# A change to a kernel

A Trainium2 kernel in raw Bass. Each change is traced through the code before it is run; then its result is given, and at the end why.

## The inputs

The reference program's inputs, by name, type and shape:

~~~text
x: float32 [6250, 256]
src: int32 [106250]
dst: int32 [106250]
edge_weight: float32 [106250]
L0_gnn_weight: float32 [256, 256]
L0_gnn_bias: float32 [256]
L1_gnn_W: float32 [256, 256]
L1_gnn_b: float32 [256]
L1_gnn_mag_w: float32 [1, 256]
L1_gnn_mag_b: float32 [1]
L1_gnn_attn_w: float32 [1, 512]
L2_gnn_W: float32 [256, 256]
L2_gnn_a: float32 [1, 512]
L3_gnn_w_neigh: float32 [256, 256]
L3_gnn_w_self: float32 [256, 256]
L3_gnn_b_self: float32 [256]
~~~

## The kernel

This version passes the check below. Parts that the changes do not touch are left out, as marked.

~~~python
import struct
from contextlib import ExitStack
import concourse.bass as bass
from concourse import mybir
P = 128
F32 = mybir.dt.float32
BF16 = mybir.dt.bfloat16
I32 = mybir.dt.int32
ALU = mybir.AluOpType
ACT = mybir.ActivationFunctionType
AX = mybir.AxisListType
N, D, E = 6250, 256, 106250
NB = -(-N // P)
# ... lines 14 to 16 left out
W = D + 3
AUX, AUX2, AUX3 = D, D + 1, D + 2
# ... lines 19 to 21 left out
LT = -(-(E - N) // P)
S = 840
SH = S // 2
assert S_REAL == LT + NB - 1 and (E - 1 - TAIL) // P < S_REAL <= S
UN = 7
# ... lines 27 to 29 left out
SLOTS = 40
# ... lines 31 to 38 left out
BIG = 2e30
LATE = 16
HALVES = ((0, 28), (28, NB))
BY_DVE = 5
# ... lines 43 to 48 stand in the diff
S0 = 832
NG0 = S0 // GR0
SLOTS0 = 3 * GR0
B0 = GR0 // 2
# ... lines 53 to 55 left out
assert S0 % GR0 == 0 and S_REAL <= S0 <= S and SLOTS0 * W <= NB * D and 4 * OWN <= SLOTS
# ... lines 57 to 62 left out
MIN_NORM, LN_EPS = 1e-15, 1e-5
TINY, LEAST = 1e-8, 1e-16
CLIP = 0.99999988079071044921875
MAX_BALL = 1.0 - 1e-5
LAYERS = 4
def gnn_program(nc, x, src, dst, edge_weight, w0, bias0, w1, b1, mag_w, mag_b, attn_w, w2, a2,
                w_neigh, w_self, b_self, out):
    with ExitStack() as ctx:
        def sb(name, shape, dt=F32):
            return ctx.enter_context(nc.sbuf_tensor(name, shape, dt))
        sems = {}
        def sem(name):
            if name not in sems:
                sems[name] = ctx.enter_context(nc.semaphore(name))
            return sems[name]
        X = sb("X", [P, NB, D])
        H = sb("H", [P, NB, W])
        A = sb("A", [P, NB, W])
        G = sb("G", [P, RING, W])
# ... lines 82 to 97 left out
        wide_rows = sb("wide_rows", [P, 4, D])
# ... lines 99 to 104 left out
        junk = G[:, 0:UN, 0:D]
# ... lines 106 to 108 left out
        cut = mv[:, :, :].rearrange("p b c -> p (b c)")[0:GR, 0:(P + 2) // 2].bitcast(BF16)[:, 0:P + 1]
        cols = sb("cols", [P, 36, NB])
        ecols = sb("ecols", [P, 18, RING])
        coef = sb("coef", [P, 2, GR0])
        x_flat = X[:, :, :].rearrange("p b d -> p (b d)")
        ring0 = x_flat[:, 0:SLOTS0 * W].rearrange("p (k w) -> p k w", k=SLOTS0)
        tiny = sb("tiny", [P, 8])
# ... lines 116 to 119 left out
        x_dram = nc.dram_tensor("x_dram", [NB * P, D], F32, kind="Internal").ap()
        psum = ctx.enter_context(nc.psum_tensor("psum", [P, 8, 512], F32))
        iota_psum = psum[:, 6, P:2 * P]
        turned = [psum[:, k, 0:D] for k in range(4)]
# ... lines 124 to 130 stand in the diff
                ncol[name] = len(ncol)
                assert len(ncol) <= 36
            return cols[:, ncol[name], :]
        def colb(name, b):
            c = col(name)
            return c[:, bass.ds(b, 1)]
        a_flat = A[:, :, :].rearrange("p b w -> p (b w)")
# ... lines 138 to 147 left out
        JW = D + GR0 // 2
# ... lines 149 to 205 left out
        left = o
# ... lines 207 to 250 left out
        def half(name, h):
            return col(name)[:, HALVES[h][0]:HALVES[h][1]]
        def part_of(t, c):
            return t[:, c * UN:c * UN + UN]
        def sweep(eng, chain, step, then=None):
# ... lines 256 to 279 left out
        def blk(t, b, lo=0, hi=D):
# ... lines 281 to 292 left out
        def _(sp):
# ... lines 294 to 313 left out
            with nc.allow_non_contiguous_dma(reason="a column"):
                sp.dma_start(wT["w1T"][:, :, AUX:AUX + 1], mag_w.rearrange("o (c p) -> p c o", p=P)).then_inc(sem("vectors_in"), 16)
# ... lines 316 to 359 left out
            sp.wait_ge(sem("used"), SLOTS + S0)
# ... lines 361 to 386 left out
            for c in range(OUTER):
                keep_x(2, c)
                if c > 1:
                    sp.wait_ge(sem("product_kept"), 4 + 3 * NB + (c - 1) * UN)
                    store_part(c - 2, A)
            for c in range(OUTER - 2, OUTER):
                sp.wait_ge(sem("product_kept"), 4 + 3 * NB + (c + 1) * UN)
# ... lines 394 to 410 left out
        def _(pool):
# ... lines 412 to 419 left out
            pool.memset(a_flat[:, left:NB * W], 0.0).then_inc(sem("sums_zero"), 1)
# ... lines 421 to 446 left out
        def _(pe):
# ... lines 448 to 487 left out
            def turn(n, source, b):
                j = n * NB + b
                if n == 0:
                    pe.wait_ge(sem("mixed"), NB + b + 1)
# ... lines 492 to 497 left out
            def mult(n, weight, width, b):
                j = n * NB + b
                pe.wait_ge(sem("turned_kept"), j + 5)
                pe.wait_ge(sem("product_kept"), j + 1)
# ... lines 502 to 504 left out
                ins.then_inc(sem("product"), 1)
# ... lines 506 to 524 left out
                pe.wait_ge(sem("sum_added"), s + 1)
# ... lines 526 to 535 left out
                pe.wait_ge(sem("sum_added"), i * SLOTS + (base(q) + k + 1))
# ... lines 537 to 650 left out
        def _(act):
# ... lines 652 to 661 left out
            def keep_turned(n, b):
                j = n * NB + b
                act.wait_ge(sem("turned"), j + 1)
                if j >= UN:
                    act.wait_ge(sem("product"), j - UN + 1)
                act.copy(vT[:, j % UN, :], turned[j % 4]).then_inc(sem("turned_kept"), 1)
            def weigh0(s):
# ... lines 669 to 671 left out
                func(hots0[:, s % HOTS0, :], equal0[:, s % GR0, :], ACT.Identity,
                     scale=coef[:, s // GR0 % 2, s % GR0:s % GR0 + 1]).then_inc(sem("hot_w"), 1)
# ... lines 674 to 682 left out
            def edge_logs(g):
                act.wait_ge(sem("sn_clipped"), g + 1)
                func(en("ln_p"), en("clip"), ACT.Ln, bias=tiny[:, 1:2])
                func(en("ln_m"), en("clip"), ACT.Ln, bias=tiny[:, 1:2], scale=-1.0).then_inc(sem("logs"), 1)
            def weighted_layer0():
                for g in range(-3, NG0):
                    for k in range(GR0):
                        if g >= 0:
                            if k == 0:
                                act.wait_ge(sem("coefs"), g + 1)
                            weigh0(g * GR0 + k)
                        if k == 4 and 0 <= g + 2 < NG0:
                            own_hots(2 * (g + 2) + 1)
                        if k == 8 and 0 <= g + 1 < NG0:
                            edge_roots(g + 1)
                        if k == 12 and 0 <= g + 1 < NG0:
# ... lines 699 to 704 stand in the diff
                if q == 0:
                    func(fade, fall, ACT.Exp, bias=zero_col[0:1, 0:1]).then_inc(sem("fade"), 1)
                act.wait_ge(sem("coef_ready"), i * 2 + (q * NG + h + 3))
            def weigh(q, i, t):
# ... lines 709 to 713 left out
            def dst_rows_in(i, first):
                act.wait_ge(sem("hot_t"), i * (2 * SUBS) + (first + 1))
                act.sem_inc(sem("act_go"), 1)
                m = first % 2
                act.dma_start(dst_rows[:, m, :, :],
                              rows_dram[bass.ds(i * SLOTS + first * BATCH, BATCH), :].rearrange("(o k) e -> o k e", o=1)
# ... lines 720 to 726 stand in the diff
                    func(H[:, b, 0:D], A[:, b, 0:D], ACT.Relu, scale=col("t1")[:, b:b + 1]).then_inc(sem("elu_in"), 1)
                if b:
                    act.wait_ge(sem("elu_in"), b)
                    func(H[:, b - 1, 0:D], H[:, b - 1, 0:D], ACT.Exp, scale=-1.0).then_inc(sem("elu_exp"), 1)
            def merge_exps():
                act.wait_ge(sem("gaps"), 1)
                func(col("kk"), col("kk"), ACT.Exp)
                func(col("be"), col("be"), ACT.Exp).then_inc(sem("gap_exps"), 1)
            def weighted(q):
                if q == 1:
# ... lines 737 to 740 left out
                    chain(func(col("be"), col("xy"), ACT.Exp))
                    for b in range(NB):
                        func(A[:, b, :], H[:, b, :], ACT.Identity, scale=col("be")[:, b:b + 1]).then_inc(sem("own_rows"), 1)
# ... lines 744 to 761 left out
            def root_first(n):
                act.wait_ge(sem("var_ready"), n + 1)
                func(part_of(col("std"), n), mv[:, n * UN:n * UN + UN, 1], ACT.Sqrt, bias=tiny[:, 0:1]).then_inc(sem("std_ready"), 1)
# ... lines 765 to 767 left out
            def square_first(b):
# ... lines 769 to 771 left out
                func(square_out[:, b % 2, :], H[:, b, 0:D], ACT.Square, accum_out=H[:, b, AUX2:AUX2 + 1]).then_inc(sem("x2_act"), 1)
            def root_part(n, c):
                act.wait_ge(sem("var_part"), (n - 1) * OUTER + c + 1)
                func(part_of(col("std"), c), mv[:, c * UN:c * UN + UN, 1], ACT.Sqrt, bias=tiny[:, 0:1]).then_inc(sem("std_part"), 1)
# ... lines 776 to 780 left out
            def square_block(source, name, b, m, into=square_out):
                if m >= 2:
                    act.wait_ge(sem("squared"), m - 1)
                func(into[:, m % 2, :], source, ACT.Square, accum_out=col(name)[:, b:b + 1]).then_inc(sem("squared"), 1)
            def norm_and_turn(n, squares=False):
                if n > 1:
                    root_part(n, 0)
                for b in range(NB + 3):
                    if b < NB:
                        norm_block(n, b)
                    if 0 < b <= NB:
# ... lines 792 to 798 stand in the diff
                act.wait_ge(sem("arg_ready"), n)
            root_first(0)
            for c in range(OUTER):
                act.wait_ge(sem("rstd_ready"), c + 1)
# ... lines 803 to 815 left out
            for i in range(len(LOW)):
                func(movers_f[i], movers_f[i], ACT.Relu, bias=col("t3")[:, i:i + 1], scale=-1.0).then_inc(sem("masks"), 1)
            act.wait_ge(sem("dst_turned"), 1)
            act.copy(rows_out[:, 0:4, :], psum[:, 0, :].rearrange("p (c e) -> p c e", c=4))
            act.copy(rows_out[:, 4:6, :], psum[:, 1, 0:2 * P].rearrange("p (c e) -> p c e", c=2))
            act.copy(rows_out[0:S - 6 * P, 6, :], psum[0:S - 6 * P, 1, 2 * P:3 * P]).then_inc(sem("rows_kept"), 1)
            asked(1)
# ... lines 823 to 829 stand in the diff
                    ins = func(half(out_, h), half(in_, h), ACT.Sqrt)
                ins.then_inc(sem("value_ready"), 1)
            def logs(n, h):
                asked(n)
                func(half("ln_p", h), half("f1", h), ACT.Ln, bias=tiny[:, 1:2])
                func(half("ln_m", h), half("f1", h), ACT.Ln, bias=tiny[:, 1:2], scale=-1.0).then_inc(sem("value_ready"), 1)
# ... lines 836 to 849 stand in the diff
                    act.wait_ge(sem("mixed"), NB + b + 1)
                    square_block(A[:, b, 0:D], "vv", b, NB + b)
                if b:
                    keep_turned(0, b - 1)
                if b == 4:
                    tanhs(6, 1, "f0", "f0")
                if b == 31:
                    roots(7, 0, ("f0", "f0"), ("f2", "f2"))
                if b == 35:
                    logs(8, 0)
                if b == 40:
                    tanhs(9, 0, "f3", "f3")
            roots(10, 1, ("f0", "f0"), ("f2", "f2"))
            for b in range(NB + 1):
# ... lines 864 to 872 stand in the diff
                    tanhs(12, 1, "f3", "f3")
                if b == 29:
                    roots(13, 0, ("f0", "f0"), ("f3", "rr"))
                if b == 33:
                    logs(14, 0)
                if b == 38:
                    tanhs(15, 0, "f1", "f0")
            roots(16, 1, ("f0", "f0"), ("f3", "rr"))
            logs(17, 1)
            root_part(1, 0)
            tanhs(18, 1, "f1", "f0")
            norm_and_turn(1, squares=True)
            asked(19)
            func(col("f0"), col("f0"), ACT.Sqrt)
            func(col("mag"), H[:, :, AUX], ACT.Sigmoid, bias=mag_b_col[:, 0:1]).then_inc(sem("value_ready"), 1)
            act.wait_ge(sem("scale_ready"), 1)
            for c in range(BY_DVE, OUTER):
                for b in part(c):
                    ins = func(H[:, b, 0:D], H[:, b, 0:D], ACT.Identity, scale=col("t1")[:, b:b + 1])
# ... lines 892 to 898 left out
            func(col("f1"), col("f0"), ACT.Tanh).then_inc(sem("value_ready"), 1)
# ... lines 900 to 909 left out
        def _(dve):
# ... lines 911 to 925 left out
            dve.sem_inc(sem("product_kept"), 4)
            dve.sem_inc(sem("sum_added"), ACC_BANKS)
# ... lines 928 to 1004 left out
            def square_rows(b):
# ... lines 1006 to 1008 left out
                stt(junk[:, b % UN, :], H[:, b, 0:D], 1.0, H[:, b, 0:D], ALU.mult, ALU.mult,
                    accum_out=H[:, b, AUX2:AUX2 + 1]).then_inc(sem("x2_dve"), 1)
# ... lines 1011 to 1036 left out
            dve.tensor_copy(col("x2"), H[:, :, AUX2])
# ... lines 1038 to 1055 left out
            dve.tensor_copy(H[:, :, AUX], col("x2")).then_inc(sem("own_squares"), 1)
# ... lines 1057 to 1079 left out
                dve.wait_ge(sem("sum_added"), i * SLOTS + (ACC_BANKS + base(q) + t))
# ... lines 1081 to 1086 left out
                stt(total, total, same, psum[:, t % ACC_BANKS, 0:W], ALU.mult, ALU.add).then_inc(sem("sum_added"), 1)
# ... lines 1088 to 1101 left out
            def ask(ins):
                ins.then_inc(sem("arg_ready"), 1)
                calls[0] += 1
            def answered():
                dve.wait_ge(sem("value_ready"), calls[0])
# ... lines 1107 to 1116 left out
            def weight_columns():
# ... lines 1118 to 1120 left out
                for j, name in ((AUX2, "at_s"), (AUX3, "at_t")):
                    for c in range(2):
                        stt(junk_a[:, c, :], wT["w1T"][:, c, 0:D], 1.0, wide[name], ALU.mult, ALU.mult,
                            accum_out=wT["w1T"][:, c, j:j + 1])
                    chain(stt(junk_a[:, 2, :], bias_1[:, 0:D], 1.0, wide[name], ALU.mult, ALU.mult,
                              accum_out=col("rho")[:, j - AUX2:j - AUX2 + 1]))
                dve.memset(bias_1[:, AUX:AUX + 1], 0.0)
                chain(dve.tensor_copy(bias_1[:, AUX2:W], col("rho")[:, 0:2]))
                for c in range(2):
                    ins = stt(junk_a[:, 1 + c, :], wT["w0T"][:, c, 0:D], 1.0, wide["bb"], ALU.mult, ALU.mult,
                              accum_out=wT["w0T"][:, c, D:D + 1])
# ... lines 1132 to 1149 left out
            def own_dot(s):
# ... lines 1151 to 1157 left out
                stt(junk0[:, q, k % 2, at:at + D + 1], psum[:, 4 + s % 4, 0:D + 1], 1.0, ring0[:, s % SLOTS0, 0:D + 1],
                    ALU.mult, ALU.mult, accum_out=en(f"dot{q}")[:, k:k + 1]).then_inc(sem("own_used"), 1)
            def equal_to(s):
                if s >= GR0:
                    dve.wait_ge(sem("hot_w"), GR + s - GR0 + 1)
                ts(equal0[:, s % GR0, :], iota_b[:, :], dst_tab[:, s:s + 1], None, ALU.is_equal).then_inc(sem("equal_0"), 1)
            def pairs(t):
                return t.rearrange("p (j m) -> p j m", m=2)
            def edge_distances(g):
                q, first = g % 2, g * GR0 % SLOTS0
                rows_ = ring0[:, first:first + GR0, :]
                y2 = rows_[:, :, AUX2]
                half = junk0[:, q, :, D:D + GR0 // 2][:, :, ::-1].rearrange("p m j -> p j m")
                dve.wait_ge(sem("own_used"), (g + 1) * GR0)
                ts(pairs(en("om")), half, 2.0, 1.0, ALU.mult, ALU.add)
                chain(stt(en("d2"), en(f"dot{q}"), -2.0, y2, ALU.mult, ALU.add))
                chain(tt(rows_[:, :, AUX3], en("d2"), en("om"), ALU.add))
                chain(tt(en("den"), en("om"), y2, ALU.mult))
                chain(tt(en("den"), rows_[:, :, AUX3], en("den"), ALU.subtract))
                chain(ts(en("inv"), en("den"), MIN_NORM, None, ALU.max))
                chain(dve.reciprocal(en("inv"), en("inv")))
                stt(en("d2"), en("d2"), 0.0, en("inv"), ALU.max, ALU.mult)
                chain(stt(en("den"), en("den"), 0.0, en("inv"), ALU.max, ALU.mult))
                chain(tt(en("den"), en("d2"), en("den"), ALU.mult))
                ts(en("sn2"), en("den"), MIN_NORM ** 2, None, ALU.max).then_inc(sem("sn2"), 1)
            def edge_scales(g):
                dve.wait_ge(sem("sn"), g + 1)
                ts(en("clip"), en("sn"), CLIP, None, ALU.min).then_inc(sem("sn_clipped"), 1)
                chain(dve.reciprocal(en("r"), en("sn")))
                chain(stt(en("r"), en("r"), 0.5, en("inv"), ALU.mult, ALU.mult))
                chain(tt(en("scale"), en("r"), w_tab[:, g * GR0:(g + 1) * GR0], ALU.mult))
            def edge_coefs(g):
# ... lines 1190 to 1195 stand in the diff
                    dve.wait_ge(sem("steps_out"), 16 * (EC + 1))
                if g >= 0:
                    at = blocks_at(mybir.EngineType.DVE, g * GR0, GR0)
                for k in range(GR0):
                    if g >= 0:
                        add_sum(-1, 0, g * GR0 + k, at[k])
                    if 0 <= g + 2 < NG0:
                        own_dot((g + 2) * GR0 + k)
                    if 0 <= g * GR0 + k + 12 < S0:
                        equal_to(g * GR0 + k + 12)
# ... lines 1206 to 1215 left out
                    if g == -3 and k == 12:
                        cuts_made()
                        links_made()
                    if g == -2 and k == 12:
# ... lines 1220 to 1344 stand in the diff
                if 0 <= j - 6 < NB:
                    keep_product(0, j - 6, A[:, j - 6, 0:D + 1])
                if 0 <= j - 7 < NB:
                    dve.wait_ge(sem("product_kept"), 4 + j - 6)
                    dot(j - 7, A[:, j - 7, 0:D], A[:, j - 7, 0:D], "mm")
                if j == 1:
                    move_1(1)
                if j == 6:
                    move_2(1)
                if j == 12:
                    move_3(1)
                if j == 35:
                    turn_1(0)
                if j == 38:
                    clip_2(0)
                if j == 42:
# ... lines 1361 to 1372 stand in the diff
                    clip_2(1)
                if j == 10:
                    turn_3(1)
                if j == 15:
                    turn_4(1)
                if j == 31:
                    log_1(0)
                if j == 35:
                    clip_2(0)
                if j == 40:
                    log_3(0)
                if j == 45:
                    log_4(0)
# ... lines 1386 to 1388 left out
            def var_part(n, c):
                dve.wait_ge(sem("stats"), (n - 1) * NB + c * UN + UN)
                now = part_of(stats, c)
# ... lines 1392 to 1422 left out
            def best_scores(i, h):
                ring_in(0, i, h)
                dve.tensor_copy(cand, ring[:, h % 2 * GR:h % 2 * GR + GR, AUX2]).then_inc(sem("scores"), 1)
# ... lines 1426 to 1450 left out
            def softmax_exponents(i, h):
# ... lines 1452 to 1454 left out
                tt(zg[h % 2], ring[:, h % 2 * GR:h % 2 * GR + GR, AUX2], psum[:, 7, 0:GR],
                   ALU.subtract).then_inc(sem("z_ready"), 1)
# ... lines 1457 to 1462 left out
                dve.wait_ge(sem("sum_added"), ACC_BANKS + base(0) + i * SLOTS + h * GR)
                chain(stt(blk(A, at, AUX3, W), blk(A, at, AUX, AUX + 1), drop, blk(A, at, AUX3, W), ALU.mult, ALU.add))
            def merge_gaps():
                z, peaks = A[:, :, AUX], A[:, :, AUX3]
                t2, t3, over, own = (col(name) for name in ("t2", "t3", "kk", "be"))
# ... lines 1468 to 1475 left out
                tt(own, H[:, :, AUX2], t3, ALU.subtract).then_inc(sem("gaps"), 1)
            def merge_shares():
                dve.wait_ge(sem("gap_exps"), 1)
                t2, over, own = (col(name) for name in ("t2", "kk", "be"))
# ... lines 1480 to 1488 left out
            def combine(b):
                stt(A[:, b, 0:D], A[:, b, 0:D], col("kk")[:, b:b + 1], H[:, b, 0:D], ALU.mult, ALU.add).then_inc(sem("combined"), 1)
            def square_combined(b):
                dve.wait_ge(sem("combined"), b + 1)
                stt(junk[:, b % UN, :], A[:, b, 0:D], 1.0, A[:, b, 0:D], ALU.mult, ALU.mult,
                    accum_out=col("aa")[:, b:b + 1]).then_inc(sem("squared_dve"), 1)
# ... lines 1495 to 1531 left out
                dve.wait_ge(sem("sum_added"), ACC_BANKS + base(0) + S_REAL)
                dve.sem_inc(sem("sum_added"), S - S_REAL)
# ... lines 1534 to 1536 left out
                chain(dve.tensor_copy(col("t0"), col("u")))
                for c in range(3):
                    chain(dve.tensor_copy(parts[:, c, :], col("t0")))
# ... lines 1540 to 1558 left out
            def weight_2(b):
                dve.reciprocal(col("t1")[:, b:b + 1], A[:, b, AUX:AUX + 1]).then_inc(sem("weights_2"), 1)
            def weighed(b):
                dve.wait_ge(sem("elu_in"), b + 1)
                ts(A[:, b, 0:D], A[:, b, 0:D], col("t1")[:, b:b + 1], 0.0, ALU.mult, ALU.min).then_inc(sem("weighed"), 1)
            def elu(b):
                dve.wait_ge(sem("elu_exp"), b + 1)
                dve.wait_ge(sem("weighed"), b + 1)
                stt(A[:, b, 0:D], H[:, b, 0:D], -1.0, A[:, b, 0:D], ALU.add, ALU.subtract).then_inc(sem("elu"), 1)
            def scored_sums():
# ... lines 1569 to 1575 left out
                def turn(i, last):
                    for h in range(2):
                        at = blocks_at(mybir.EngineType.DVE, i * SLOTS + h * GR, GR)
                        for k in range(GR):
# ... lines 1580 to 1582 left out
                            done = i * SLOTS + h * GR + k - LT
# ... lines 1584 to 1601 left out
                dve.wait_ge(sem("sum_added"), ACC_BANKS + base(1) + S_REAL)
                dve.sem_inc(sem("sum_added"), S - S_REAL)
# ... lines 1604 to 1611 left out
            def plain_sums():
# ... lines 1613 to 1618 left out
                dve.wait_ge(sem("product_kept"), 4 + 4 * NB)
                chain(dve.tensor_copy(iota_psum, iota_node[:, :]))
                ones(0, 0)
                def turn(i, last):
                    for t in range(SLOTS):
# ... lines 1624 to 1635 left out
                        done = i * SLOTS + t - LT - UN
                        if done >= 0 and done % UN == 0:
                            degrees(done // UN)
                        if done >= 0:
                            add_mean(done)
# ... lines 1641 to 1643 left out
            def add_hidden(b):
                stt(X[:, b, :], H[:, b, 0:D], col("t1")[:, b:b + 1], X[:, b, :], ALU.mult,
                    ALU.add).then_inc(sem("x_new"), 1)
                if b == 2:
                    log_1(1)
                if b == 5:
                    clip_2(1)
                if b == 9:
                    log_3(1)
                if b == 13:
                    log_4(1)
            def keep_biased(b):
                dve.wait_ge(sem("product"), NB + b + 1)
# ... lines 1657 to 1663 stand in the diff
            dve.sem_inc(sem("scale_ready"), 1)
            dve.memset(H[:, :, AUX], 1.0)
            tt(H[:, :, AUX2], H[:, :, AUX2], col("t1"), ALU.mult)
            chain(tt(H[:, :, AUX3], H[:, :, AUX3], col("t1"), ALU.mult))
            chain(ts(H[:, :, AUX3], H[:, :, AUX3], -1.0, -1e9, ALU.mult, ALU.add))
            for c in range(OUTER):
                if c < BY_DVE:
                    for b in part(c):
                        ins = rows(H, "t1", b)
# ... lines 1673 to 1681 left out
            for b in range(NB):
                combine(b)
                if b > SQ_ACT:
# ... lines 1685 to 1687 left out
            for c in range(2):
                for j, name in enumerate(("a_src", "a_dst")):
                    chain(stt(junk[:, 2 * c + j, :], wT["w2T"][:, c, 0:D], 1.0, wide[name], ALU.mult, ALU.mult,
                              accum_out=wT["w2T"][:, c, D + j:D + j + 1]))
# ... lines 1692 to 1698 stand in the diff
            chain(tt(col("t1"), col("t1"), col("f1"), ALU.mult))
            chain(tt(col("t2"), col("t1"), col("f0"), ALU.mult))
            ts(col("t3"), col("t2"), 0.95, None, ALU.is_gt)
            chain(ts(col("t4"), col("t2"), 1e-8, None, ALU.add))
            chain(dve.reciprocal(col("t4"), col("t4")))
            chain(ts(col("t4"), col("t4"), 0.95, -1.0, ALU.mult, ALU.add))
            chain(tt(col("t4"), col("t4"), col("t3"), ALU.mult))
            chain(ts(col("t4"), col("t4"), 1.0, None, ALU.add))
            chain(tt(col("t1"), col("t1"), col("t4"), ALU.mult))
            chain(tt(col("t1"), col("t1"), col("be"), ALU.mult))
# ... lines 1709 to 1714 left out
            def scores_in(c):
                dve.wait_ge(sem("product_kept"), 4 + 2 * NB + c * UN + UN)
                chain(dve.tensor_copy(part_of(col("u"), c), H[:, c * UN:c * UN + UN, AUX]))
                dve.memset(H[:, c * UN:c * UN + UN, AUX], -1.0).then_inc(sem("scores_in"), 1)
# ... lines 1719 to 1731 left out
            def add_elu(b):
                x_in_again(1, b)
                dve.wait_ge(sem("elu"), b + 1)
                tt(X[:, b, :], X[:, b, :], A[:, b, 0:D], ALU.add).then_inc(sem("x_new"), 1)
            norm_pipe(3, add_elu, lambda b: keep_product(3, b, A[:, b, 0:D]), None)
            plain_sums()
            dve.wait_ge(sem("sum_added"), ACC_BANKS + base(2) + S_REAL)
# ... lines 1739 to 1756 left out
~~~

## The check

Each version is built for the chip and then run in the instruction-level simulator with its race detector on. The run must end, and the outputs must be finite and agree with the reference within bounds. A version can fail by a data race, a semaphore race, a deadlock, NaN or inf, wrong values, a read of memory that it has not written, or a refusal by the build. The simulator fills memory that was never written with NaN and refuses most reads of bytes that still belong to an earlier tile. The race detector takes semaphore waits and drains, with what follows from them, as order. Queue order serves between TensorE's matmuls and transposes, except in the row-tile case below; on another engine it does not order a compute instruction's write after an earlier compute instruction's read, whatever the distance. It also counts as data races, when nothing orders them, two engines on one PSUM bank and 32-partition quadrant, reads included; two matmuls from different row tiles of one tiling mode into one bank and quadrant; and two Pool instructions in which different Q7 cores both read or both write the same 16 partitions, the cores being counted from each operand's start partition. A wait on an engine's compute instruction covers its earlier compute instructions. Most reads of SBUF or PSUM bytes last written under another tensor's name are refused, padding included.

## Change 1, to the kernel above

~~~diff
--- before.py
+++ after.py
@@ -43,6 +43,9 @@
 X_LATE = (3, 4, 5)
 ELU_LAG = HOTS + 2
 SQ_ACT = 36
+MIX_LAG, SQUARE_LAG = 6, 10
+CUT_ACT = tuple(b for b in range(NB) if b % 5 in (1, 3))
+CUT_DVE = tuple(b for b in range(NB) if b % 5 not in (1, 3))
 CW = S + 4
 assert S % SLOTS == 0 and SLOTS == 2 * GR
 GR0 = 16
@@ -124,7 +127,7 @@
         product = [psum[:, 4 + k, 0:W] for k in range(4)]
         late_turned, late_product = psum[:, 4, 0:D], psum[:, 5, 0:D]
         ncol = {}
-        also = {"al2": "mag", "om2": "u", "iom": "msum", "omg": "vsum"}
+        also = {"mn": "moff", "al2": "mag", "om2": "u", "iom": "msum", "omg": "vsum"}
         def col(name):
             name = also.get(name, name)
             if name not in ncol:
@@ -699,6 +702,16 @@
                             edge_logs(g + 1)
                         if k == 15 and g + 3 < NG0:
                             own_hots(2 * (g + 3))
+                        done = g * GR0 + k - LT - SQUARE_LAG
+                        if done >= 0:
+                            square_sums(done)
+                        if done == 31:
+                            roots(3, 0, ("f0", "f0"))
+                        if done == 36:
+                            tanhs(4, 0, "f0", "f0")
+            def square_sums(b):
+                act.wait_ge(sem("mixed"), b + 1)
+                square_block(A[:, b, 0:D], "aa", b, b)
             def group_coefs(q, i, h):
                 act.wait_ge(sem("z_ready"), i * 2 + (q * NG + h + 1))
                 func(cg[h % 2], zg[h % 2], ACT.Exp).then_inc(sem("coef_ready"), 1)
@@ -720,7 +733,7 @@
                               .to_broadcast([P, BATCH, P])).then_inc(sem(f"dst_rows{m}"), 16)
             def square_sum(b):
                 act.wait_ge(sem("combined"), b + 1)
-                square_block(A[:, b, 0:D], "aa", b, 4 * NB + b, wide_rows[:, 2:4, :])
+                square_block(A[:, b, 0:D], "aa", b, 3 * NB + len(CUT_ACT) + b, wide_rows[:, 2:4, :])
             def elu_parts(b):
                 if b < NB:
                     act.wait_ge(sem("weights_2"), b + 1)
@@ -792,7 +805,7 @@
                         keep_turned(n, b - 1)
                     if squares and b > 2:
                         act.wait_ge(sem("product_kept"), n * NB + b + 2)
-                        square_block(H[:, b - 3, 0:D], "mm", b - 3, 3 * NB + b - 3)
+                        square_block(H[:, b - 3, 0:D], "mm", b - 3, 2 * NB + len(CUT_ACT) + b - 3)
                     if b < NB and b % UN == 3 and b // UN + 1 < OUTER:
                         root_part(n, b // UN + 1)
             def asked(n):
@@ -823,7 +836,6 @@
             func(tiny[:, 3:4], tiny[:, 2:3], ACT.Sqrt).then_inc(sem("value_ready"), 1)
             asked(2)
             func(tiny[:, 4:5], tiny[:, 3:4], ACT.Tanh).then_inc(sem("value_ready"), 1)
-            weighted_layer0()
             def roots(n, h, *pairs):
                 asked(n)
                 for out_, in_ in pairs:
@@ -836,14 +848,10 @@
             def tanhs(n, h, out_, in_):
                 asked(n)
                 func(half(out_, h), half(in_, h), ACT.Tanh).then_inc(sem("value_ready"), 1)
+            weighted_layer0()
             act.wait_ge(sem("weights_in"), 16 * 4)
-            for b in range(NB):
-                act.wait_ge(sem("mixed"), b + 1)
-                square_block(A[:, b, 0:D], "aa", b, b)
-                if b == 28:
-                    roots(3, 0, ("f0", "f0"))
-                if b == 34:
-                    tanhs(4, 0, "f0", "f0")
+            for b in range(S0 - LT - SQUARE_LAG, NB):
+                square_sums(b)
             roots(5, 1, ("f0", "f0"))
             for b in range(NB + 1):
                 if b < NB:
@@ -864,9 +872,9 @@
                 if b < NB:
                     act.wait_ge(sem("mixed"), 2 * NB + b + 1)
                     func(H[:, b, 0:D], A[:, b, 0:D], ACT.Relu, scale=col("al")[:, b:b + 1]).then_inc(sem("cut"), 1)
-                if b:
+                if b - 1 in CUT_ACT:
                     act.wait_ge(sem("cut"), b)
-                    square_block(H[:, b - 1, 0:D], "rr", b - 1, 2 * NB + b - 1)
+                    square_block(H[:, b - 1, 0:D], "rr", b - 1, 2 * NB + CUT_ACT.index(b - 1))
                 if b == 3:
                     logs(11, 1)
                 if b == 8:
@@ -1190,6 +1198,124 @@
                 dve.wait_ge(sem("logs"), g + 1)
                 chain(tt(en("log"), en("ln_p"), en("ln_m"), ALU.subtract))
                 tt(coef[:, g % 2, :], en("log"), en("scale"), ALU.mult).then_inc(sem("coefs"), 1)
+            def mix(b, times, name, plus):
+                stt(A[:, b, 0:D], times, col(name)[:, b:b + 1], plus, ALU.mult, ALU.add).then_inc(sem("mixed"), 1)
+            def dot(b, left, right, name):
+                stt(junk[:, b % UN, :], left, 1.0, right, ALU.mult, ALU.mult,
+                    accum_out=col(name)[:, b:b + 1]).then_inc(sem("dotted"), 1)
+            def keep_product(n, b, out_):
+                dve.wait_ge(sem("product"), n * NB + b + 1)
+                return dve.tensor_copy(out_, product[(n * NB + b) % 4][:, 0:out_.shape[1]]).then_inc(sem("product_kept"), 1)
+            def mobius(h, x2, y2, xy):
+                num1, t1, inv = half("num1", h), half("t1", h), half("inv", h)
+                chain(stt(num1, half(xy, h), 2.0, y2, ALU.mult, ALU.add))
+                tt(t1, half(x2, h), y2, ALU.mult)
+                chain(ts(num1, num1, 1.0, None, ALU.add))
+                chain(stt(t1, half(xy, h), 2.0, t1, ALU.mult, ALU.add))
+                chain(ts(t1, t1, 1.0, MIN_NORM, ALU.add, ALU.max))
+                chain(dve.reciprocal(inv, t1))
+            def half_log(h):
+                chain(tt(half("t3", h), half("ln_p", h), half("ln_m", h), ALU.subtract))
+                chain(ts(half("t3", h), half("t3", h), 0.5, None, ALU.mult))
+                chain(dve.reciprocal(half("t4", h), half("f0", h)))
+            def move_1(h):
+                lo, hi = HALVES[h]
+                dve.wait_ge(sem("squared"), hi)
+                chain(tt(half("xa", h), A[:, lo:hi, AUX2], A[:, lo:hi, AUX3], ALU.subtract))
+                tt(half("t1", h), half("t0", h), half("x2", h), ALU.mult)
+                chain(stt(half("xa", h), half("xa", h), 0.5, A[:, lo:hi, AUX], ALU.mult, ALU.subtract))
+                chain(tt(half("xa", h), half("xa", h), half("t1", h), ALU.add))
+                tt(half("xa", h), half("xa", h), half("omg", h), ALU.mult)
+                chain(tt(half("aa", h), half("aa", h), half("om2", h), ALU.mult))
+                ask(ts(half("f0", h), half("aa", h), MIN_NORM ** 2, None, ALU.max))
+            def move_2(h):
+                answered()
+                chain(tt(half("t1", h), half("f0", h), half("r", h), ALU.mult))
+                chain(ts(half("t1", h), half("t1", h), MIN_NORM, None, ALU.max))
+                chain(dve.reciprocal(half("t2", h), half("t1", h)))
+                ask(tt(half("f0", h), half("t1", h), half("hl", h), ALU.mult))
+            def move_3(h):
+                answered()
+                chain(tt(half("t2", h), half("t2", h), half("r", h), ALU.mult))
+                chain(tt(half("kk", h), half("f0", h), half("t2", h), ALU.mult))
+                tt(half("xy", h), half("kk", h), half("xa", h), ALU.mult)
+                chain(tt(half("t1", h), half("kk", h), half("kk", h), ALU.mult))
+                chain(tt(half("y2", h), half("t1", h), half("aa", h), ALU.mult))
+                mobius(h, "x2", half("y2", h), "xy")
+                chain(ts(half("num1", h), half("num1", h), TINY, None, ALU.add))
+                tt(half("al", h), half("num1", h), half("inv", h), ALU.mult)
+                dve.reciprocal(half("t2", h), half("num1", h))
+                chain(tt(half("be", h), half("om", h), half("kk", h), ALU.mult))
+                tt(half("be", h), half("be", h), half("omg", h), ALU.mult)
+                chain(tt(half("al2", h), half("al", h), half("al", h), ALU.mult))
+                chain(tt(half("be", h), half("be", h), half("t2", h), ALU.mult))
+            def turn_1(h):
+                dve.wait_ge(sem("squared"), NB + HALVES[h][1])
+                dve.wait_ge(sem("dotted"), HALVES[h][1])
+                tt(half("vv", h), half("vv", h), half("al2", h), ALU.mult)
+                chain(tt(half("mn", h), half("mm", h), half("al2", h), ALU.mult))
+                ts(half("f0", h), half("vv", h), MIN_NORM ** 2, None, ALU.max)
+                ask(ts(half("f2", h), half("mn", h), MIN_NORM ** 2, None, ALU.max))
+            def clip_2(h):
+                answered()
+                ask(ts(half("f1", h), half("f0", h), CLIP, None, ALU.min))
+            def turn_3(h):
+                answered()
+                half_log(h)
+                chain(tt(half("t3", h), half("t3", h), half("t4", h), ALU.mult))
+                ask(tt(half("f3", h), half("f2", h), half("t3", h), ALU.mult))
+            def turn_4(h):
+                answered()
+                rho, hl = half("rho", h), half("hl", h)
+                chain(dve.reciprocal(half("t4", h), half("f2", h)))
+                chain(tt(rho, half("f3", h), half("t4", h), ALU.mult))
+                chain(tt(half("t1", h), rho, rho, ALU.mult))
+                chain(tt(hl, half("t1", h), half("mn", h), ALU.mult))
+                chain(tt(half("t2", h), rho, half("al", h), ALU.mult))
+                chain(tt(half("xy", h), half("t2", h), A[:, HALVES[h][0]:HALVES[h][1], AUX], ALU.mult))
+                chain(ts(half("y2", h), half("xy", h), 0.0, tiny[:, 6:7], ALU.mult, ALU.add))
+                mobius(h, "hl", half("y2", h), "xy")
+                chain(ts(half("num1", h), half("num1", h), TINY, None, ALU.add))
+                ts(half("be", h), hl, -1.0, 1.0, ALU.mult, ALU.add)
+                chain(tt(half("t2", h), half("num1", h), half("t2", h), ALU.mult))
+                chain(ts(half("t2", h), half("t2", h), LEAST, None, ALU.add))
+                tt(half("al", h), half("t2", h), half("inv", h), ALU.mult)
+                chain(dve.reciprocal(half("t2", h), half("t2", h)))
+                chain(tt(half("be", h), half("be", h), half("t2", h), ALU.mult))
+                chain(tt(half("al2", h), half("al", h), half("al", h), ALU.mult))
+            def log_1(h):
+                lo, hi = HALVES[h]
+                be, t2, aa = half("be", h), half("t2", h), half("aa", h)
+                chain(ts(t2, be, tiny[:, 6:7], None, ALU.mult))
+                chain(stt(t2, A[:, lo:hi, AUX], 2.0, t2, ALU.mult, ALU.add))
+                chain(tt(t2, t2, be, ALU.mult))
+                chain(tt(aa, t2, half("mm", h), ALU.add))
+                chain(tt(aa, aa, half("al2", h), ALU.mult))
+                dve.wait_ge(sem("squared"), 2 * NB + sum(b < hi for b in CUT_ACT))
+                dve.wait_ge(sem("dotted"), NB + sum(b < hi for b in CUT_DVE))
+                ask(ts(half("f0", h), half("aa", h), MIN_NORM ** 2, None, ALU.max))
+            def log_3(h):
+                answered()
+                half_log(h)
+                chain(tt(half("f2", h), half("t3", h), half("t4", h), ALU.mult))
+                chain(tt(half("f3", h), half("f3", h), half("f2", h), ALU.mult))
+                ask(ts(half("f0", h), half("f3", h), MIN_NORM, None, ALU.max))
+            def log_4(h):
+                answered()
+                t1, t2 = half("t1", h), half("t2", h)
+                chain(dve.reciprocal(t1, half("f0", h)))
+                chain(tt(t1, t1, half("f1", h), ALU.mult))
+                chain(tt(t2, t1, half("f0", h), ALU.mult))
+                chain(ts(t2, t2, MIN_NORM, None, ALU.max))
+                chain(dve.reciprocal(t2, t2))
+                tt(t1, t1, half("f2", h), ALU.mult)
+                chain(ts(t2, t2, MAX_BALL, 1.0, ALU.mult, ALU.min))
+                chain(tt(t1, t1, t2, ALU.mult))
+            def mix_sums(b):
+                if b % UN == 0:
+                    c = b // UN
+                    chain(stt(part_of(col("t0"), c), A[:, c * UN:c * UN + UN, AUX3], -1.0, part_of(col("iom"), c), ALU.mult, ALU.mult))
+                mix(b, H[:, b, 0:D], "t0", A[:, b, 0:D])
             bias_scaled()
             for g in range(-3, NG0):
                 if g == 0:
@@ -1220,125 +1346,20 @@
                         weight_columns()
                     if g == -1 and k == 0:
                         node_scalars()
+                    done = g * GR0 + k - LT - MIX_LAG
+                    if done >= 0:
+                        mix_sums(done)
+                    if done == 33:
+                        move_1(0)
+                    if done == 38:
+                        move_2(0)
+                    if done == 43:
+                        move_3(0)
+            for b in range(S0 - LT - MIX_LAG, NB):
+                mix_sums(b)
             dve.wait_ge(sem("sum_added"), ACC_BANKS + S0)
             chain(dve.memset(X[:, NB - 1, :], 0.0))
             dve.sem_inc(sem("x_padded"), 1)
-            chain(stt(col("t0"), A[:, :, AUX3], -1.0, col("iom"), ALU.mult, ALU.mult))
-            def mix(b, times, name, plus):
-                stt(A[:, b, 0:D], times, col(name)[:, b:b + 1], plus, ALU.mult, ALU.add).then_inc(sem("mixed"), 1)
-            def dot(b, left, right, name):
-                stt(junk[:, b % UN, :], left, 1.0, right, ALU.mult, ALU.mult,
-                    accum_out=col(name)[:, b:b + 1]).then_inc(sem("dotted"), 1)
-            def keep_product(n, b, out_):
-                dve.wait_ge(sem("product"), n * NB + b + 1)
-                return dve.tensor_copy(out_, product[(n * NB + b) % 4][:, 0:out_.shape[1]]).then_inc(sem("product_kept"), 1)
-            def mobius(h, x2, y2, xy):
-                num1, t1, inv = half("num1", h), half("t1", h), half("inv", h)
-                chain(stt(num1, half(xy, h), 2.0, y2, ALU.mult, ALU.add))
-                tt(t1, half(x2, h), y2, ALU.mult)
-                chain(ts(num1, num1, 1.0, None, ALU.add))
-                chain(stt(t1, half(xy, h), 2.0, t1, ALU.mult, ALU.add))
-                chain(ts(t1, t1, 1.0, MIN_NORM, ALU.add, ALU.max))
-                chain(dve.reciprocal(inv, t1))
-            def half_log(h):
-                chain(tt(half("t3", h), half("ln_p", h), half("ln_m", h), ALU.subtract))
-                chain(ts(half("t3", h), half("t3", h), 0.5, None, ALU.mult))
-                chain(dve.reciprocal(half("t4", h), half("f0", h)))
-            def move_1(h):
-                dve.wait_ge(sem("squared"), HALVES[h][1])
-                dve.wait_ge(sem("dotted"), HALVES[h][1])
-                tt(half("xa", h), half("xa", h), half("omg", h), ALU.mult)
-                chain(tt(half("aa", h), half("aa", h), half("om2", h), ALU.mult))
-                ask(ts(half("f0", h), half("aa", h), MIN_NORM ** 2, None, ALU.max))
-            def move_2(h):
-                answered()
-                chain(tt(half("t1", h), half("f0", h), half("r", h), ALU.mult))
-                chain(ts(half("t1", h), half("t1", h), MIN_NORM, None, ALU.max))
-                chain(dve.reciprocal(half("t2", h), half("t1", h)))
-                ask(tt(half("f0", h), half("t1", h), half("hl", h), ALU.mult))
-            def move_3(h):
-                answered()
-                chain(tt(half("t2", h), half("t2", h), half("r", h), ALU.mult))
-                chain(tt(half("kk", h), half("f0", h), half("t2", h), ALU.mult))
-                tt(half("xy", h), half("kk", h), half("xa", h), ALU.mult)
-                chain(tt(half("t1", h), half("kk", h), half("kk", h), ALU.mult))
-                chain(tt(half("y2", h), half("t1", h), half("aa", h), ALU.mult))
-                mobius(h, "x2", half("y2", h), "xy")
-                chain(ts(half("num1", h), half("num1", h), TINY, None, ALU.add))
-                tt(half("al", h), half("num1", h), half("inv", h), ALU.mult)
-                dve.reciprocal(half("t2", h), half("num1", h))
-                chain(tt(half("be", h), half("om", h), half("kk", h), ALU.mult))
-                tt(half("be", h), half("be", h), half("omg", h), ALU.mult)
-                chain(tt(half("al2", h), half("al", h), half("al", h), ALU.mult))
-                chain(tt(half("be", h), half("be", h), half("t2", h), ALU.mult))
-            def turn_1(h):
-                dve.wait_ge(sem("squared"), NB + HALVES[h][1])
-                dve.wait_ge(sem("dotted"), NB + HALVES[h][1])
-                tt(half("vv", h), half("vv", h), half("al2", h), ALU.mult)
-                chain(tt(half("mm", h), half("mm", h), half("al2", h), ALU.mult))
-                ts(half("f0", h), half("vv", h), MIN_NORM ** 2, None, ALU.max)
-                ask(ts(half("f2", h), half("mm", h), MIN_NORM ** 2, None, ALU.max))
-            def clip_2(h):
-                answered()
-                ask(ts(half("f1", h), half("f0", h), CLIP, None, ALU.min))
-            def turn_3(h):
-                answered()
-                half_log(h)
-                chain(tt(half("t3", h), half("t3", h), half("t4", h), ALU.mult))
-                ask(tt(half("f3", h), half("f2", h), half("t3", h), ALU.mult))
-            def turn_4(h):
-                answered()
-                rho, hl = half("rho", h), half("hl", h)
-                chain(dve.reciprocal(half("t4", h), half("f2", h)))
-                chain(tt(rho, half("f3", h), half("t4", h), ALU.mult))
-                chain(tt(half("t1", h), rho, rho, ALU.mult))
-                chain(tt(hl, half("t1", h), half("mm", h), ALU.mult))
-                chain(tt(half("t2", h), rho, half("al", h), ALU.mult))
-                chain(tt(half("xy", h), half("t2", h), A[:, HALVES[h][0]:HALVES[h][1], AUX], ALU.mult))
-                chain(ts(half("y2", h), half("xy", h), 0.0, tiny[:, 6:7], ALU.mult, ALU.add))
-                mobius(h, "hl", half("y2", h), "xy")
-                chain(ts(half("num1", h), half("num1", h), TINY, None, ALU.add))
-                ts(half("be", h), hl, -1.0, 1.0, ALU.mult, ALU.add)
-                chain(tt(half("t2", h), half("num1", h), half("t2", h), ALU.mult))
-                chain(ts(half("t2", h), half("t2", h), LEAST, None, ALU.add))
-                tt(half("al", h), half("t2", h), half("inv", h), ALU.mult)
-                chain(dve.reciprocal(half("t2", h), half("t2", h)))
-                chain(tt(half("be", h), half("be", h), half("t2", h), ALU.mult))
-                chain(tt(half("al2", h), half("al", h), half("al", h), ALU.mult))
-            def log_1(h):
-                dve.wait_ge(sem("squared"), 2 * NB + HALVES[h][1])
-                dve.wait_ge(sem("dotted"), 2 * NB + HALVES[h][1])
-                chain(tt(half("aa", h), half("aa", h), half("al2", h), ALU.mult))
-                ask(ts(half("f0", h), half("aa", h), MIN_NORM ** 2, None, ALU.max))
-            def log_3(h):
-                answered()
-                half_log(h)
-                chain(tt(half("f2", h), half("t3", h), half("t4", h), ALU.mult))
-                chain(tt(half("f3", h), half("f3", h), half("f2", h), ALU.mult))
-                ask(ts(half("f0", h), half("f3", h), MIN_NORM, None, ALU.max))
-            def log_4(h):
-                answered()
-                t1, t2 = half("t1", h), half("t2", h)
-                chain(dve.reciprocal(t1, half("f0", h)))
-                chain(tt(t1, t1, half("f1", h), ALU.mult))
-                chain(tt(t2, t1, half("f0", h), ALU.mult))
-                chain(ts(t2, t2, MIN_NORM, None, ALU.max))
-                chain(dve.reciprocal(t2, t2))
-                tt(t1, t1, half("f2", h), ALU.mult)
-                chain(ts(t2, t2, MAX_BALL, 1.0, ALU.mult, ALU.min))
-                chain(tt(t1, t1, t2, ALU.mult))
-            for j in range(NB + 2):
-                if 0 <= j - 1 < NB:
-                    mix(j - 1, H[:, j - 1, 0:D], "t0", A[:, j - 1, 0:D])
-                if j >= 2:
-                    dve.wait_ge(sem("mixed"), j - 1)
-                    dot(j - 2, H[:, j - 2, 0:D], A[:, j - 2, 0:D], "xa")
-                if j == 31:
-                    move_1(0)
-                if j == 36:
-                    move_2(0)
-                if j == 41:
-                    move_3(0)
             for j in range(NB + 7):
                 if 0 <= j - 1 < NB:
                     mix(j - 1, A[:, j - 1, 0:D], "be", H[:, j - 1, 0:D])
@@ -1361,12 +1382,12 @@
                     turn_3(0)
                 if j == 46:
                     turn_4(0)
-            for j in range(NB + 2):
+            for j in range(NB + 4):
                 if 0 <= j - 1 < NB:
                     mix(j - 1, wide["bb"], "be", A[:, j - 1, 0:D])
-                if j >= 2:
-                    dve.wait_ge(sem("mixed"), 2 * NB + j - 1)
-                    dot(j - 2, A[:, j - 2, 0:D], A[:, j - 2, 0:D], "aa")
+                if j - 4 in CUT_DVE:
+                    dve.wait_ge(sem("cut"), j - 3)
+                    dot(j - 4, H[:, j - 4, 0:D], H[:, j - 4, 0:D], "rr")
                 if j == 1:
                     turn_1(1)
                 if j == 5:
@@ -1657,7 +1678,7 @@
                 tt(H[:, b, :], product[(NB + b) % 4], bias_1, ALU.add).then_inc(sem("product_kept"), 1)
             norm_pipe(1, add_hidden, keep_biased, None)
             dve.wait_ge(sem("product_kept"), 4 + 2 * NB)
-            dve.wait_ge(sem("squared"), 4 * NB)
+            dve.wait_ge(sem("squared"), 3 * NB + len(CUT_ACT))
             scalar_func(ts(col("f0"), col("mm"), 1e-24, None, ALU.max))
             chain(dve.reciprocal(col("t1"), col("f0")))
             chain(stt(col("t1"), col("mag"), 1.5, col("t1"), ALU.mult, ALU.mult))
@@ -1692,7 +1713,7 @@
             tt(col("t4"), col("be"), col("be"), ALU.mult).then_inc(sem("share_square"), 1)
             dve.wait_ge(sem("share_square"), 1)
             dve.wait_ge(sem("squared_dve"), NB - SQ_ACT)
-            dve.wait_ge(sem("squared"), 4 * NB + SQ_ACT)
+            dve.wait_ge(sem("squared"), 3 * NB + len(CUT_ACT) + SQ_ACT)
             chain(tt(col("aa"), col("aa"), col("t4"), ALU.mult))
             scalar_func(ts(col("f0"), col("aa"), MIN_NORM ** 2, None, ALU.max))
             chain(dve.reciprocal(col("t1"), col("f0")))
~~~

### Trace

1. Hunks in order.
   - Constants: MIX_LAG 6, SQUARE_LAG 10, and CUT_ACT/CUT_DVE, which split NB blocks.
   - Column alias "mn" on "moff".
   - ACT `weighted_layer0` gains `square_sums`, `roots(3)` and `tanhs(4)`.
   - `square_sum` and the `norm_and_turn` squares get new ordinals.
   - `weighted_layer0()` moves below its helpers, and ACT's old squaring loop shrinks to a tail.
   - The ACT `cut` loop squares only CUT_ACT.
   - DVE helpers move up. `mix_sums` is added. `move_1` takes `xa` from A's AUX columns. `turn_1` and `turn_4` use `mn`. `log_1` gets an expanded squared norm.
   - The DVE layer-0 loop gains `mix_sums` and `move_*`, with a tail. The old `t0`/mix/dot loop goes, and the wait for all sums now stands after the mixes.
   - The third DVE loop does dots of H into "rr" for CUT_DVE. Two `squared` thresholds change.

2. Constants. NB = 49, LT = 782, S_REAL = 830, S0 = 832, NG0 = 52, and group 51 holds slots 816..831. `done` in DVE is s - 788: slot 788 gives 0 and slot 831 gives 43, and the tail range(44, 49) finishes it. In ACT `done` is s - 792: it ends at 39, and the tail is range(40, 49). Each block is mixed and squared once.

3. Can the two engines block each other in the merged loop? ACT `square_sums(27)` at slot 819 waits `mixed` >= 28, given by DVE at slot 815. DVE `move_1(0)` at slot 821 waits `squared` >= 28, and slot 821's sum already needs ACT's hot of slot 821. `roots(3)` at ACT slot 823 needs `move_1` of slot 821. `move_2(0)` at slot 826 needs the roots of slot 823. `tanhs(4)` at slot 828 needs `move_2` of slot 826. `move_3(0)` at slot 831 needs the tanh of slot 828. Each of these new waits points to an earlier slot, so they close no cycle among themselves.

4. `squared` counts. "aa" takes ordinals 0..48 and "vv" 49..97. CUT_ACT has residues 1 (1..46, ten) and 3 (3..48, ten), which makes 20 entries, so "rr" takes 98..117. "mm" starts at 2*49+20 = 118 and ends at 166, and the wait 3*49+20 = 167 matches. `square_sum` starts at 167, and its wait is 167+SQ_ACT. Parity and `squared >= m-1` in `square_block` continue without a gap.

5. `dotted` counts. "xa" no longer adds any. "mm" gives 49, and `turn_1` waits 28 or 49. `log_1` then waits NB plus the CUT_DVE entries below hi. This agrees.

6. Third loop, possible hang. DVE at j waits `cut` >= j-3, ACT's step b = j-4, whose mix came at j-3. ACT `logs(11)` at b = 3 needs `clip_2(1)` at j = 5. Block 1 is in CUT_ACT, so j = 5 has no cut wait, and j = 4 needs only cut 1. `tanhs(12)` at b = 8 needs `turn_3(1)` at j = 10; the last cut wait before it is block 5 at j = 9. `roots(13)` at b = 29 needs `log_1(0)` at j = 31, which follows the dot of block 27, cut 28. Steps 33/35 and 38/40 work alike. Junk rows repeat after seven blocks. The cut wait carries ACT's wait on a recent `mixed`, which covers the old dot.

7. New names and scaling. "mn" is written in `turn_1` before `turn_4` reads it; "mm" thus stays unscaled for `log_1`. `log_1` forms be*(2*A_AUX + be*tiny6) + mm, times al2, the squared norm of m + be*bias. A's AUX comes from `keep_product(0, ..., 0:D+1)`. H there is relu(al*A), so "rr" from H matches the former quantity. `xa` from the AUX sums rests on what ring rows carry in AUX; the line that fills it is not printed.

8. When is a block's sum final? There are at most LT + b slots for blocks 0..b, so block b ends at slot LT+b-1 at the latest. `mix_sums(b)` with b % 7 == 0 reads AUX3 of b..b+6 at slot LT+6+b, and block b+6 ends by slot LT+b+5. Is that write complete? `add_sum(s)` first waits `sum_added` >= ACC_BANKS + base + t, so sums 0..s-1 are complete. Sum s itself is not covered.

9. Where does the uncovered sum land?
   - For b = 0, slot 788 reads AUX3 of blocks 0..6, while slot 788's own sum goes to a later block.
   - For b = 21, slot 809 reads blocks 21..27; by the bound slot 809 is past them.
   - For b = 42, slot 830 reads `A[:, 42:49, AUX3]`, block 48 included. Slot 830 is the first past S_REAL, yet layer 0 runs `add_sum` for all slots up to S0 = 832. A padding slot after the last real one belongs naturally to the last block, 48; the table that gives it is left out.

10. The sequence at slot 830 is then `stt(total, total, same, psum[...])` writing A[:, 48, 0:W], followed by `chain(stt(part_of(t0, 6), A[:, 42:49, AUX3], ...))`. `own_dot` and `equal_to` are both off, since g+2 = 53 and s+12 = 842. `mix_sums(42)` has no wait before its first read. The `chain` wraps that read and waits only afterwards. A same-engine read after write on the vector engine needs a wait or an explicit drain; the Trainium skill's VectorE page says the DRAIN after every op does not make it safe and shows stale tails. Formerly `dve.wait_ge(sem("sum_added"), ACC_BANKS + S0)` stood before the `t0` computation; it now stands after every mix. A zero addend keeps the value the same, but the accesses remain unordered.

11. Does the same catch `mix(48)` against sum 831? After `add_sum(831)` comes `mix_sums(43)`, then `move_3(0)` with its chains. A wait on a later vector instruction covers the earlier ones, so blocks 44..48 in the tail are safe. Only slot 830 is open.

12. In-place mixing against ACT's squares: the next loop rewrites A[:, 0] at j = 1 after `move_1(0)` waited `squared` >= 28, and `move_1(1)` at j = 1 waits 49 before block 28 is reached. This is ordered. Where `square_out` lives during layer 0 is not printed.

13. Weighing: counts, cross-engine order and new names hold. The open place is the AUX3 read of blocks 42..48 straight after sum 830. If padding slots name block 48, it is met on every run. The forecast is a data race there; the unprinted block table and `add_sum` body are the main doubt.

Verdict before the run: it fails with a data race (chance of passing: 42 in 100).

### Result

The version failed with a data race.

~~~text
RaceCondition: Single-core race (core 0)
READ(A) without proper synchronization with prior op WRITE(A) which is DVE instruction #3772, but this READ is only synchronized with DVE instructions through #3770.
Prior Instruction I-66996 : DVE TensorScalarPtr out=[dt.float32@A_set:R[DVE_tmp_66994][[12691, 128], [1, 259]]] in=[dt.float32@A_set:R[DVE_tmp_66994][[12691, 128], [1, 259]], dt.float32@same_tab_set+830:[[840, 128], [1, 1]], dt.float32@psum_set+1024:[[4096, 128], [1, 259]]] op0=AluOpType.mult reverse0=False op1=AluOpType.add reverse1=False apply_transpose=False is_tensor_scalar_addr=False is_scalar_tensor_tensor=True is_tensor_tensor_scan=False negate_second_output=False  update:S[sum_added]++1
Current Instruction I-66997 : DVE TensorScalarPtr out=[dt.float32@cols_set+1022:[[1764, 128], [1, 7]]] in=[dt.float32@A_set+11136:[[12691, 128], [259, 7]], -1, dt.float32@cols_set+1365:[[1764, 128], [1, 7]]] op0=AluOpType.mult reverse0=False op1=AluOpType.mult reverse1=False apply_transpose=False is_tensor_scalar_addr=False is_scalar_tensor_tensor=True is_tensor_tensor_scan=False negate_second_output=False  update:S[vec_step]++1
~~~

## Trying a fix

Step 10 found it: #3772 is sum 830 (`same_tab_set+830`) writing A. The unsynchronized read takes AUX3 of blocks 42..48 (`A_set+11136`), ordered only through #3770. `mix_sums` must wait for its own slot's sum before that read; only b = 42 is open.

~~~diff
--- before.py
+++ after.py
@@ -1315,4 +1315,5 @@
                 if b % UN == 0:
                     c = b // UN
+                    dve.wait_ge(sem("sum_added"), ACC_BANKS + LT + MIX_LAG + b + 1)
                     chain(stt(part_of(col("t0"), c), A[:, c * UN:c * UN + UN, AUX3], -1.0, part_of(col("iom"), c), ALU.mult, ALU.mult))
                 mix(b, H[:, b, 0:D], "t0", A[:, b, 0:D])
~~~

For b = 42 the wait asks for ACC_BANKS + 831, the count that sum 830 itself brings, so the write is complete before the read. Each such sum is issued just before its wait, so no deadlock arises. Sum 831 follows the chained read. Remaining risk: a fault after slot 830, in the H dots into "rr" or the reordered norms, or a value error in `xa`. The printed algebra and counts agree, so a pass is likely. Chance of passing: 85 in 100.

The patched version passed the check.

The pass confirms that a wait on the sum's own increment closes the reported race and that nothing else failed this check; the patched version was not run on a chip. It cures the fault and keeps all mixes early. The wait also stands at b = 0, 7, ..., 35, where step 8's bound needs none; there it holds the read behind a sum to another block. That only b = 42 is open rests on the unprinted block table. No other printed place needs mending.

## Why change 1 failed

An unwaited VectorE read of bytes that the previous VectorE instruction writes is unordered; the result shows it, and the Trainium skill's VectorE page measured stale reads. Before the change, the wait for `ACC_BANKS + S0` stood ahead of the `t0` computation and covered every sum, padding included. Whether the chip's values would change depends on what the padding sum adds, which is not printed.

The trace in hindsight. The forecast was right. Steps 8 to 10 decided it, and they hold: the one-slot margin leaves sum s uncovered, and the overlap comes at slot 830. Step 9 took block 48 from an unprinted table; the result settles that the write overlaps the read, though it prints no block number. Step 10 relied on `add_sum`, of which only the wait and the `stt` are printed, and on `chain`, whose body is not printed; the result bears out that neither orders the pair. Its "A zero addend keeps the value the same" stays open. The `xa` source that step 7 left open gave values within bounds once the patched version passed. No second fault showed.

To carry over. When work on running sums is moved into the loop that adds them, check every trip, padding slots included, for a read of bytes that the sum issued just before may write; a wait inside that sum covers only earlier ones.
